# A change to a kernel

A Trainium2 kernel in raw Bass. Each change is traced through the code before it is run; then its result is given, and at the end why.

## The inputs

From the reference program:

~~~python
kernel_name = 'mk_xattn_ffn_d1_seqx_r4_284fc3'
~~~

The reference program's inputs, by name, type and shape:

~~~text
x: float32 [8, 256, 256]
ctx_1024: float32 [8, 120, 256]
L0_xattn_ln_m_g: float32 [256]
L0_xattn_ln_m_b: float32 [256]
L0_xattn_ln_l_g: float32 [256]
L0_xattn_ln_l_b: float32 [256]
L0_xattn_Wq: float32 [256, 1024]
L0_xattn_Wkv: float32 [256, 2048]
L0_xattn_Wout: float32 [1024, 256]
L0_ffn_gate_w: float32 [256, 8]
L0_ffn_w1: float32 [8, 256, 1024]
L0_ffn_w3: float32 [8, 256, 1024]
L0_ffn_w2: float32 [8, 1024, 256]
~~~

## The kernel

This version passes the check below. Parts that the changes do not touch are left out, as marked.

~~~python
import concourse.bass as bass
from concourse import mybir
from contextlib import ExitStack
def cross_attention_then_routed_ffn(
    nc: bass.Bass,
    x: bass.AP,
    context: bass.AP,
    ln_m_g: bass.AP,
    ln_m_b: bass.AP,
    ln_l_g: bass.AP,
    ln_l_b: bass.AP,
    Wq: bass.AP,
# ... lines 13 to 19 left out
):
    fp32, fp32r, bf16 = mybir.dt.float32, mybir.dt.float32r, mybir.dt.bfloat16
    i32, u32 = mybir.dt.int32, mybir.dt.uint32
# ... lines 23 to 25 left out
    P = 128
    B, NQ, D = x.shape
    NCTX = context.shape[1]
    NKV = NCTX + NQ
    INNER = Wq.shape[1]
    DH = 64
    PAIRS = INNER // P
    DC = D // P
    QC = NQ // P
    KC = -(-NKV // P)
    KROWS = [min(P, NKV - P * c) for c in range(KC)]
    LNT = 1 + QC
    TPP = 2 * QC
    SCALE = DH ** -0.5
    HALF = INNER // 2
    EPS = 1e-5
    TOK = B * NQ // P
    E, _, F = w1.shape
    FC = F // P
    FH = F // 2
    TILES = (2 * B * NQ + E * P) // P
    SLOTS = TILES * P
    assert TILES % 2 == 0 and QC == 2 and DC == 2 and KC == 3 and PAIRS == 8
    PIECES = 6
    PW = DC * F // 2
    W3AT, W2AT, WCOLS = DC * F, 2 * DC * F, 2 * DC * F + FC * D
    x1_dram = nc.dram_tensor("x1_scratch", (TOK * P, D), fp32, kind="Internal").ap()
    xs_dram = nc.dram_tensor("slot_rows", (SLOTS, D), fp32, kind="Internal").ap()
    ys_dram = nc.dram_tensor("slot_outputs", (SLOTS, D), fp32, kind="Internal").ap()
    stack = ExitStack()
    sems = {}
    def sem(name):
        if name not in sems:
            sems[name] = stack.enter_context(nc.semaphore(name))
        return sems[name]
    with stack:
        def sb(name, shape, dt, ctx=stack):
            return ctx.enter_context(nc.sbuf_tensor(name, shape, dt))
        ident = sb("ident", [P, P], fp32)
        xn_all = sb("xn_all", [P, TOK, D], fp32)
        raw = sb("raw", [P, 2, PW], fp32)
# ... lines 67 to 73 left out
        attn = ExitStack()
        stage = sb("stage", [P, 4, 2048], fp32, attn)
        sb("stage_pad", [P, 4096], fp32, attn)
        wk_s = sb("wk_s", [P, 2, DC, INNER], fp32r, attn)
        wq_s = sb("wq_s", [P, 2, DC, INNER], fp32r, attn)
        wv_s = sb("wv_s", [P, 2, DC, INNER], fp32r, attn)
# ... lines 80 to 104 stand in the diff
        xnT = sb("xnT", [P, 2, DC, P], fp32)
        lg = sb("lg", [P, TOK, E], fp32)
        mx = sb("mx", [P, TOK], fp32)
# ... lines 108 to 119 left out
        before = sb("before", [P, E, E], fp32)
# ... lines 121 to 126 left out
        xg = sb("xg", [P, 2, D], fp32)
# ... lines 128 to 131 left out
        y_sb = sb("y_sb", [P, 2, D], fp32)
        yk = sb("yk", [P, 4, 2, D], fp32)
        xf = sb("xf", [P, 4, D], fp32)
        banks = [stack.enter_context(nc.psum_tensor(f"bank{n}", [P, 512], fp32)) for n in range(8)]
        PROJ, SCORE, TRANS, ACC, HEADS = banks[0:2], banks[2:4], banks[4:6], banks[6], banks[7]
        def wait(eng, s, value):
            if not (isinstance(value, int) and value <= 0):
                eng.wait_ge(s, value)
        def split_product(outp, stationary, moving, first, last, **kw):
            for n, (a, b) in enumerate(((0, 0), (0, 1), (1, 0))):
                ins = nc.tensor.matmul(outp, stationary(a), moving(b), start=first and n == 0,
                                       stop=last and n == 2, **kw)
            return ins
# ... lines 145 to 151 left out
        def step_items(b, q):
            b, q = b + q // PAIRS, q % PAIRS
            found = []
            for n, what in enumerate(ITEMS[q]):
                ahead = what[0] == "x" or what[:2] == ("v", 0) or (q == PAIRS - 1 and what in ("q", "k"))
                if not (isinstance(b, int) and b + ahead >= B):
                    found.append((b * OFFSET[PAIRS] + (AHEAD + OFFSET[q] + n), (AHEAD + OFFSET[q] + n) % 2,
                                  what, b + 1 if ahead else b))
            return found
# ... lines 161 to 200 stand in the diff
        xg_loaded, xg_trans, xg_hi, xg_ready = [sem(f"xg_loaded{n}") for n in range(2)], sem("xg_trans"), sem("xg_hi"), sem("xg_ready")
        h_done, silu_done, g_done = sem("h_done"), sem("silu_done"), sem("g_done")
        gT_done, gT_hi, gT_ready = sem("gT_done"), sem("gT_hi"), sem("gT_ready")
        y_done, y_copied, y_stored = sem("y_done"), sem("y_copied"), [sem(f"y_stored{n}") for n in range(2)]
# ... lines 205 to 208 left out
        x_rows = x.rearrange("b (c p) d -> b p c d", p=P)
        x1_rows = x1_dram.rearrange("(b c p) d -> b p c d", p=P, c=QC)
        xs_rows = xs_dram.rearrange("(t p) d -> t p d", p=P)
        ys_rows = ys_dram.rearrange("(t p) d -> t p d", p=P)
        out_rows = out.rearrange("b (c p) d -> (b c) p d", p=P)
# ... lines 214 to 232 stand in the diff
                         Wkv[:, 0:INNER].rearrange("(c p) n -> p c n", p=P)).then_inc(stage_loaded, 16)
            sp.dma_start(stage[:, 1, :].rearrange("p (c n) -> p c n", c=DC),
                         Wq.rearrange("(c p) n -> p c n", p=P)).then_inc(stage_loaded, 16)
            sp.dma_start(stage[:, 2, :].rearrange("p (c n) -> p c n", c=DC),
                         Wkv[:, INNER:2 * INNER].rearrange("(c p) n -> p c n", p=P)).then_inc(stage_loaded, 16)
            sp.dma_start(stage[:, 3, :].rearrange("p (c n) -> p c n", c=PAIRS),
                         Wout.rearrange("(c p) n -> p c n", p=P)).then_inc(stage_loaded, 16)
            for n, vector in enumerate((ln_m_g, ln_m_b, ln_l_g, ln_l_b)):
# ... lines 241 to 246 stand in the diff
                load_xres(b + 1)
# ... lines 248 to 273 stand in the diff
                sp.dma_start(xf[:, i % 4, :], x1_tiles[i]).then_inc(xf_loaded[i % 4], 16)
                if i >= 2:
                    sp.wait_ge(out_ready, i - 1)
                    sp.dma_start(out_rows[i - 2], xf[:, (i - 2) % 4, :]).then_inc(out_stored[(i - 2) % 4], 16)
# ... lines 278 to 284 left out
        def _(pool):
            nc.gpsimd.memset(xin[:, 0, :], 0.0).then_inc(consts, 1)
            nc.gpsimd.memset(ident[:, :], 0.0).then_inc(consts, 1)
# ... lines 288 to 316 stand in the diff
                    pool.sem_inc(turns_taken, 1)
                    nc.gpsimd.tensor_copy(kvT[:, 0, d, :], kvT_f[:, d, :]).then_inc(kvT_ready, 1)
# ... lines 319 to 335 stand in the diff
                                    base=0, pattern=[[1, E], [-1, E]], channel_multiplier=0).then_inc(consts, 1)
            pool.wait_ge(xs_zeroed, 16)
            pool.wait_ge(routed, 1)
# ... lines 339 to 351 left out
            for i in range(TOK):
                wait(pool, out_ready, i - 3)
                for k in range(2):
                    nc.gpsimd.indirect_dma_start(
                        out=yk[:, i % 4, k, :], out_offset=None, in_=ys_dram,
# ... lines 357 to 399 stand in the diff
            def xg_split(t, par):
                act.wait_ge(xg_trans, t + 1)
# ... lines 402 to 409 stand in the diff
                    for half in range(2):
                        act.wait_ge(gT_done, 2 * (t - 1) + half + 1)
                        wait(act, y_done, t - 1)
                        nc.scalar.activation(gT[:, 0, 4 * half:4 * half + 4, :],
                                             banks[4 + half][:, :].rearrange("p (c n) -> p c n", c=4),
                                             ACT.Copy).then_inc(gT_hi, 1)
                if tile_on(t):
                    for half in range(2):
                        act.wait_ge(h_done, 4 * t + 2 * half + 1)
# ... lines 419 to 424 stand in the diff
                at = [0]
                def link(ins):
                    at[0] += 1
# ... lines 428 to 494 stand in the diff
                    wait(dve, kvT_ready, 2 * DC * b)
# ... lines 496 to 518 stand in the diff
                dve.wait_ge(exp_done, TPP * (s + 1))
                wait(dve, o_ready, s)
                nc.vector.reciprocal(rinv[:, :], rowsum[:, par, :]).then_inc(rinv_done, 1)
# ... lines 522 to 524 left out
                nc.vector.tensor_tensor(o_sb[:, :, :].rearrange("p c (h d) -> p (c h) d", h=2),
                                        HEADS[:, 0:QC * P].rearrange("p (j d) -> p j d", d=DH),
                                        rinv[:, :].rearrange("p (j o) -> p j o", o=1).broadcast_to([P, TPP, DH]),
                                        ALU.mult).then_inc(o_ready, 1)
# ... lines 529 to 563 stand in the diff
                nc.vector.tensor_copy(xnT[:, i % 2, :, :], PROJ[i % 2][:, 0:D].rearrange("p (c n) -> p c n", c=DC)
# ... lines 565 to 571 stand in the diff
                for m in shape[1:]:
                    n *= m
# ... lines 574 to 606 left out
            shape = [P, E, steps_of]
# ... lines 608 to 611 left out
            shape = [P, E, E]
# ... lines 613 to 622 left out
            shape = [P, TILES, E - 1]
# ... lines 624 to 657 left out
            for i in range(TOK):
# ... lines 659 to 664 left out
                v.scalar_tensor_tensor(x_i, yk[:, i % 4, 1, :], w_top[:, 1, i:i + 1], x_i,
                                       ALU.mult, ALU.add).then_inc(out_ready, 1)
# ... lines 667 to 674 stand in the diff
                    for d in range(DC):
                        ins = split_product(PROJ[bank][:, 0:NKV - lo], lambda a: w[:, a, d, cols],
                                            lambda a: kvT[:, a, d, lo:NKV], d == 0, d == DC - 1)
                elif what[0] == "x":
                    d = what[2]
                    pe.wait_ge(z_ready, b + 1)
                    for n_tile in range(LNT):
                        rows = NCTX if n_tile == 0 else P
                        at = 0 if n_tile == 0 else NCTX + (n_tile - 1) * P
                        ins = T.transpose(PROJ[bank][:, at:at + rows], z[0:rows, n_tile, d * P:(d + 1) * P],
                                          ident[0:rows, 0:rows])
                else:
                    half, c = what[1], what[2]
                    rows = slice(c * P, c * P + KROWS[c])
                    for d in range(DC):
                        ins = split_product(PROJ[bank][0:KROWS[c], :], lambda a: kvT[:, a, d, rows],
                                            lambda a: wv_s[:, a, d, half * HALF:(half + 1) * HALF],
                                            d == 0, d == DC - 1)
# ... lines 693 to 704 stand in the diff
                c, h, par = j // 2, j % 2, q % 2
                if j == 0:
                    pe.wait_ge(qk_ready, 2 * (s + 1))
                wait(pe, exp_done, t - 1)
                rows = slice(h * DH, (h + 1) * DH)
                split_product(SCORE[j % 2][:, 0:NKV], lambda a: qT[rows, par, a, c * P:(c + 1) * P],
                              lambda a: kT[rows, par, a, :], True, True).then_inc(scores_done, 1)
# ... lines 712 to 720 stand in the diff
                s = b * PAIRS + q
                bb, p = b + q // PAIRS, q % PAIRS
                h = j % 2
# ... lines 724 to 734 stand in the diff
                for c in range(QC):
                    ins = T.transpose(HEADS[:, (QC + c) * P:(QC + c + 1) * P], o_sb[:, c, :], ident[:, :])
# ... lines 737 to 747 left out
                ins.then_inc(wout_done, 1)
            def step(b, q):
# ... lines 750 to 760 stand in the diff
                    if prev:
                        transpose_probs(b, q - 1, j)
                        if j >= 1:
                            probs_times_v(b, q - 1, j - 1)
                    if last and j == 2:
# ... lines 766 to 779 stand in the diff
                                   start=d == 0, stop=d == DC - 1)
                ins.then_inc(gates_done, 1)
# ... lines 782 to 792 left out
            cols = both[:, :, :].rearrange("p i e -> p (i e)")
# ... lines 794 to 809 left out
            def hidden(t, par, w):
                for half in range(2):
                    for m in range(2):
# ... lines 813 to 816 left out
                        for d in range(DC):
                            at = m * W3AT + d * F + half * FH
# ... lines 819 to 829 left out
            def expert_out(t, w):
                pe.wait_ge(gT_ready, 2 * (t + 1))
                wait(pe, y_copied, t)
                for n in range(FC):
                    at = W2AT + n * D
# ... lines 835 to 865 left out
    shape = arrays["in_x"].shape
# ... lines 867 to 870 left out
~~~

## The check

Each version is built for the chip and then run in the instruction-level simulator with its race detector on. The run must end, and the outputs must be finite and agree with the reference within bounds. A version can fail by a data race, a semaphore race, a deadlock, NaN or inf, wrong values, a read of memory that it has not written, or a refusal by the build. The simulator fills memory that was never written with NaN and refuses most reads of bytes that still belong to an earlier tile.

## Change 1, to the kernel above

~~~diff
--- before.py
+++ after.py
@@ -80,25 +80,25 @@
         wo_s = sb("wo_s", [P, 2, PAIRS, D], fp32r, attn)
         qT = sb("qT", [P, 2, 2, NQ], fp32r, attn)
         kT = sb("kT", [P, 2, 2, NKV], fp32r, attn)
-        probs = sb("probs", [P, 2, TPP, KC * P], fp32, attn)
-        probsT = sb("probsT", [P, TPP, KC, P], fp32, attn)
-        v_sb = sb("v_sb", [P, KC, INNER], fp32, attn)
+        probs = sb("probs", [P, TPP, KC * P], fp32, attn)
+        probsT = sb("probsT", [P, 2, 2, KC, P], fp32r, attn)
+        v_s = sb("v_s", [P, 2, KC, INNER], fp32r, attn)
         kvT_f = sb("kvT_f", [P, DC, NKV], fp32, attn)
         kvT = sb("kvT", [P, 2, DC, NKV], fp32r, attn)
         xin = sb("xin", [P, LNT, D], fp32, attn)
         z = sb("z", [P, LNT, D], fp32, attn)
-        xres = sb("xres", [P, QC, D], fp32, attn)
         x1 = sb("x1", [P, QC, D], fp32, attn)
         o_sb = sb("o_sb", [P, QC, P], fp32, attn)
         oT = sb("oT", [P, 2, QC * P], fp32r, attn)
         negmax = sb("negmax", [P, 2, TPP], fp32, attn)
         rowsum = sb("rowsum", [P, 2, TPP], fp32, attn)
         rinv = sb("rinv", [P, TPP], fp32, attn)
-        stats = sb("stats", [P, LNT, 6], fp32, attn)
-        mv = sb("mv", [P, LNT, 2], fp32, attn)
-        nve = sb("nve", [P, LNT], fp32, attn)
-        nt = sb("nt", [P, LNT], fp32, attn)
-        rstd = sb("rstd", [P, LNT], fp32, attn)
+        stats = sb("stats", [P, 2, LNT, 6], fp32, attn)
+        mv = sb("mv", [P, 2, LNT, 2], fp32, attn)
+        nve = sb("nve", [P, 2, LNT], fp32, attn)
+        nt = sb("nt", [P, 2, LNT], fp32, attn)
+        rstd = sb("rstd", [P, 2, LNT], fp32, attn)
+        three_halves = sb("three_halves", [P, LNT], fp32, attn)
         attn.close()
         W = sb("W", [P, 2, 2, WCOLS], fp32r)
         zero = sb("zero", [P, D], fp32)
@@ -161,40 +161,41 @@
         FIRST_X = [(d, d % 2, ("x", 0, d), 0) for d in range(DC)]
         FIRST_QKV = [(DC + n, (DC + n) % 2, what, 0) for n, what in enumerate(["q", "k"] + [("v", 0, c) for c in range(KC)])]
         def steps(eng, step):
-            step(0, 0)
-            step(0, 1)
+            for q in range(3):
+                step(0, q)
             with eng.Fori(0, B - 1) as b:
-                for q in range(2, PAIRS + 2):
+                for q in range(3, PAIRS + 3):
                     step(b, q)
-            for q in range(2, PAIRS + 2):
+            for q in range(3, PAIRS + 3):
                 step(B - 1, q)
         def stage_on(b, q, lag):
             return not (isinstance(b, int) and not 0 <= b * PAIRS + q - lag < B * PAIRS)
         def tile_steps(eng, step):
             for t in range(3):
                 step(t, t % 2, t // 2)
-            with eng.Fori(1, TILES // 2 - 1) as i:
+            with eng.Fori(1, TILES // 2 - 2) as i:
                 step(2 * i + 1, 1, i)
                 step(2 * i + 2, 0, i + 1)
-            step(TILES - 1, 1, TILES // 2 - 1)
-            step(TILES, 0, TILES // 2)
+            for t in range(TILES - 3, TILES + 1):
+                step(t, t % 2, t // 2)
         def tile_on(t):
             return not (isinstance(t, int) and not 0 <= t < TILES)
-        xin_loaded, xin_free = sem("xin_loaded"), sem("xin_free")
+        xin_loaded = sem("xin_loaded")
         xres_loaded, x1_stored = sem("xres_loaded"), sem("x1_stored")
+        seeds_ready, newton_step, z_mid = sem("seeds_ready"), sem("newton_step"), sem("z_mid")
         small_loaded, stage_loaded = sem("small_loaded"), sem("stage_loaded")
         w_hi, w_ready = sem("w_hi"), sem("w_ready")
         consts, turns_taken = sem("consts"), sem("turns_taken")
         prep_step, fin_step, route_step = sem("prep_step"), sem("fin_step"), sem("route_step")
         z_ready, affine_done, kvT_ready = sem("z_ready"), sem("affine_done"), sem("kvT_ready")
-        proj_done, proj_free = sem("proj_done"), sem("proj_free")
-        qk_hi, qk_ready, v_ready = sem("qk_hi"), sem("qk_ready"), sem("v_ready")
+        proj_done = sem("proj_done")
+        qk_hi, qk_ready, v_hi, v_ready = sem("qk_hi"), sem("qk_ready"), sem("v_hi"), sem("v_ready")
         scores_done, max_done, exp_done = sem("scores_done"), sem("max_done"), sem("exp_done")
-        trans_done, pt_act, pt_dve, av_done = sem("trans_done"), sem("pt_act"), sem("pt_dve"), sem("av_done")
+        trans_done, pT_hi, pT_ready, av_done = sem("trans_done"), sem("pT_hi"), sem("pT_ready"), sem("av_done")
         rinv_done, o_ready = sem("rinv_done"), sem("o_ready")
         oT_done, oT_hi, oT_ready, wout_done = sem("oT_done"), sem("oT_hi"), sem("oT_ready"), sem("wout_done")
-        x1_ready, xn_ready = sem("x1_ready"), sem("xn_ready")
-        raw_loaded, raw_hi, pieces_ready = [sem(f"raw_loaded{n}") for n in range(2)], sem("raw_hi"), sem("pieces_ready")
+        x1_ready, x1_seeds, xn_ready = sem("x1_ready"), sem("x1_seeds"), sem("xn_ready")
+        raw_loaded, hi_loaded, pieces_ready = [sem(f"raw_loaded{n}") for n in range(2)], sem("hi_loaded"), sem("pieces_ready")
         zero_set, xs_zeroed, scattered = sem("zero_set"), sem("xs_zeroed"), sem("scattered")
         xnT_done, xnT_ready, gates_done, lg_done = sem("xnT_done"), sem("xnT_ready"), sem("gates_done"), sem("lg_done")
         gate_exp, routed, both_ready, ranks_done = sem("gate_exp"), sem("routed"), sem("both_ready"), sem("ranks_done")
@@ -214,19 +215,31 @@
         x1_tiles = x1_dram.rearrange("(t p) d -> t p d", p=P)
         def zero_fill_source():
             return zero[:, :].rearrange("p (o d) -> p o d", o=1).broadcast_to([P, TILES, D])
+        def stage_of(n, w):
+            return stage[:, n, :].rearrange("p (c m) -> p c m", c=w.shape[2])
+        def raw_piece(e, n):
+            if n < 2 * DC:
+                return raw[:, n % 2, :], (w1, w3)[n // DC][e, (n % DC) * P:(n % DC + 1) * P, :]
+            return (raw[:, n % 2, :].rearrange("p (c d) -> p c d", d=D),
+                    w2[e, (n - 2 * DC) * FH:(n - 2 * DC + 1) * FH, :].rearrange("(c p) d -> p c d", p=P))
         @block.sync
         def _(sp):
             def load_xin(b):
-                wait(sp, xin_free, b)
+                wait(sp, z_mid, b)
                 sp.dma_start(xin[0:NCTX, 0, :], context[b]).then_inc(xin_loaded, 16)
                 sp.dma_start(xin[:, 1:LNT, :], x_rows[b]).then_inc(xin_loaded, 16)
             def load_xres(b):
                 if not isinstance(b, int):
                     sp.wait_ge(x1_stored, 16 * b)
-                sp.dma_start(xres[:, :, :], x_rows[b]).then_inc(xres_loaded, 16)
+                    sp.wait_ge(xn_ready, b)
+                sp.dma_start(x1[:, :, :], x_rows[b]).then_inc(xres_loaded, 16)
             def store_x1(b):
                 sp.wait_ge(x1_ready, 1 + b + 1)
                 sp.dma_start(x1_rows[b], x1[:, :, :]).then_inc(x1_stored, 16)
+            def load_raw(e):
+                for n in range(PIECES):
+                    wait(sp, pieces_ready, e * PIECES + n - 1)
+                    sp.dma_start(*raw_piece(e, n)).then_inc(raw_loaded[n % 2], 16)
             sp.wait_ge(consts, 1)
             load_xin(0)
             sp.dma_start(stage[:, 0, :].rearrange("p (c n) -> p c n", c=DC),
@@ -241,6 +254,7 @@
                 sp.dma_start(affine[:, n, :], vector.rearrange("(c p) -> p c", p=P), allow_slow_non_contiguous=True).then_inc(small_loaded, 16)
             sp.dma_start(gate_sb[:, :, :], gate_w.rearrange("(c p) e -> p c e", p=P)).then_inc(small_loaded, 16)
             load_xres(0)
+            load_raw(0)
             with sp.Fori(0, B - 1) as b:
                 load_xin(b + 1)
                 store_x1(b)
@@ -248,26 +262,8 @@
             store_x1(B - 1)
             sp.wait_ge(zero_set, 1)
             sp.dma_start(xs_dram.rearrange("(t p) d -> p t d", p=P), zero_fill_source()).then_inc(xs_zeroed, 16)
-            def load_slots(t, par):
-                if tile_on(t):
-                    wait(sp, xg_trans, t - 1)
-                    sp.dma_start(xg[:, par, :], xs_rows[t]).then_inc(xg_loaded[par], 16)
-            def store_y(t, par):
-                sp.wait_ge(y_copied, t + 1)
-                sp.dma_start(ys_rows[t], y_sb[:, par, :]).then_inc(y_stored[par], 16)
-            sp.wait_ge(scattered, 32 * TOK)
-            load_slots(0, 0)
-            load_slots(1, 1)
-            def step(t, par):
-                load_slots(t + 2 if not isinstance(t, int) or t + 2 < TILES else TILES, par)
-                if not isinstance(t, int) or t >= 1:
-                    store_y(t - 1, 1 - par)
-            step(0, 0)
-            with sp.Fori(0, TILES // 2 - 2) as i:
-                step(2 * i + 1, 1)
-                step(2 * i + 2, 0)
-            for t in range(TILES - 3, TILES + 1):
-                step(t, t % 2)
+            with sp.Fori(1, E) as e:
+                load_raw(e)
             for i in range(TOK):
                 wait(sp, out_ready, i - 3)
                 wait(sp, out_stored[i % 4], 16 * (i // 4))
@@ -288,29 +284,58 @@
             pool.wait_ge(consts, 2)
             nc.gpsimd.affine_select(out=ident[:, :], in_=ident[:, :], compare_op=ALU.not_equal, fill=1.0,
                                     base=0, pattern=[[-1, P]], channel_multiplier=1).then_inc(consts, 1)
-            nc.gpsimd.memset(probs[:, :, :, NKV:KC * P], 0.0).then_inc(consts, 1)
-            def load_piece(e, n):
-                if n < 2 * DC:
-                    src = (w1, w3)[n // DC][e, (n % DC) * P:(n % DC + 1) * P, :]
-                    dst = raw[:, n % 2, :]
-                else:
-                    src = w2[e, (n - 2 * DC) * FH:(n - 2 * DC + 1) * FH, :].rearrange("(c p) d -> p c d", p=P)
-                    dst = raw[:, n % 2, :].rearrange("p (c d) -> p c d", d=D)
-                pool.dma_start(dst, src).then_inc(raw_loaded[n % 2], 16)
+            nc.gpsimd.memset(probs[:, :, NKV:KC * P], 0.0).then_inc(consts, 1)
             def split_expert(e):
+                for n, w in enumerate((w1, w3)):
+                    pool.dma_start(W[:, e % 2, 0, n * W3AT:(n + 1) * W3AT].rearrange("p (c f) -> p c f", c=DC),
+                                   w[e].rearrange("(c p) f -> p c f", p=P)).then_inc(hi_loaded, 16)
+                pool.dma_start(W[:, e % 2, 0, W2AT:WCOLS].rearrange("p (c d) -> p c d", c=FC),
+                               w2[e].rearrange("(c p) d -> p c d", p=P)).then_inc(hi_loaded, 16)
+                pool.wait_ge(hi_loaded, 48 * (e + 1))
                 for n in range(PIECES):
                     k = e * PIECES + n
                     cols = slice(n * PW, (n + 1) * PW)
                     pool.wait_ge(raw_loaded[n % 2], 16 * (k // 2 + 1))
-                    nc.gpsimd.tensor_copy(W[:, e % 2, 0, cols], raw[:, n % 2, :]).then_inc(raw_hi, 1)
-                    pool.wait_ge(raw_hi, k + 1)
                     nc.gpsimd.tensor_tensor(W[:, e % 2, 1, cols], raw[:, n % 2, :], W[:, e % 2, 0, cols],
                                             ALU.subtract).then_inc(pieces_ready, 1)
-                    if k + 2 < E * PIECES:
-                        pool.wait_ge(pieces_ready, k + 1)
-                        load_piece((k + 2) // PIECES, (k + 2) % PIECES)
-            load_piece(0, 0)
-            load_piece(0, 1)
+            NEWTON = 12
+            POOL_STEPS = 2 * NEWTON + 2 + NEWTON + 1
+            def newton(link, k, n):
+                y, t = rstd[:, k, 0:n], nt[:, k, 0:n]
+                for _ in range(3):
+                    link(nc.gpsimd.tensor_tensor(t, y, y, ALU.mult))
+                    link(nc.gpsimd.tensor_tensor(t, t, nve[:, k, 0:n], ALU.mult))
+                    link(nc.gpsimd.tensor_tensor(t, t, three_halves[:, 0:n], ALU.add))
+                    link(nc.gpsimd.tensor_tensor(y, y, t, ALU.mult))
+            def pool_chain(start):
+                at = [0]
+                def link(ins):
+                    at[0] += 1
+                    ins.then_inc(newton_step, 1)
+                    pool.wait_ge(newton_step, start + at[0])
+                return link
+            def centred(outp, inp, k, n, op):
+                by = mv[:, k, 0:n, 0] if op == ALU.subtract else rstd[:, k, 0:n]
+                return nc.gpsimd.tensor_tensor(outp, inp, by.unsqueeze(2).broadcast_to([P, n, D]), op)
+            def prepare(b, start):
+                link = pool_chain(start)
+                pool.wait_ge(seeds_ready, 2 * b + 1)
+                newton(link, 0, LNT)
+                link(centred(z[:, :, :], xin[:, :, :], 0, LNT, ALU.subtract))
+                centred(z[:, :, :], z[:, :, :], 0, LNT, ALU.mult).then_inc(z_mid, 1)
+                pool.wait_ge(seeds_ready, 2 * b + 2)
+                newton(link, 0, QC)
+                link(centred(z[:, 1:LNT, :], z[:, 1:LNT, :], 0, QC, ALU.subtract))
+                centred(z[:, 1:LNT, :], z[:, 1:LNT, :], 0, QC, ALU.mult).then_inc(z_ready, 1)
+            def finish_batch(b, start):
+                link = pool_chain(start)
+                pool.wait_ge(x1_seeds, b + 1)
+                newton(link, 1, QC)
+                rows = xn_all[:, bass.ds(b * QC, QC), :]
+                pool.sem_inc(turns_taken, 1)
+                link(centred(rows, x1[:, :, :], 1, QC, ALU.subtract))
+                pool.sem_inc(turns_taken, 1)
+                centred(rows, rows, 1, QC, ALU.mult).then_inc(xn_ready, 1)
             def split_kvT(b):
                 for d in range(DC):
                     pool.wait_ge(affine_done, 2 * DC * b + 2 * (d + 1))
@@ -319,17 +344,24 @@
                     pool.wait_ge(kvT_ready, 2 * DC * b + 2 * d + 1)
                     nc.gpsimd.tensor_tensor(kvT[:, 1, d, :], kvT_f[:, d, :], kvT[:, 0, d, :],
                                             ALU.subtract).then_inc(kvT_ready, 1)
+            nc.gpsimd.memset(three_halves[:, :], 1.5).then_inc(consts, 1)
+            pool.wait_ge(consts, 5)
+            prepare(0, 0)
             split_kvT(0)
             pool.wait_ge(w_ready, 4)
             split_expert(0)
-            with pool.Fori(1, B) as b:
-                split_kvT(b)
-            pool.wait_ge(xn_ready, TOK)
+            FIRST = 2 * NEWTON + 2
+            with pool.Fori(0, B - 1) as b:
+                prepare(b + 1, POOL_STEPS * b + FIRST)
+                split_kvT(b + 1)
+                finish_batch(b, POOL_STEPS * b + 2 * FIRST)
+            finish_batch(B - 1, POOL_STEPS * (B - 1) + FIRST)
+            pool.wait_ge(xn_ready, B)
             nc.gpsimd.memset(zero[:, :], 0.0).then_inc(zero_set, 1)
             nc.gpsimd.iota(iota_i[:, :], pattern=[[1, TILES]], base=0, channel_multiplier=0).then_inc(consts, 1)
             nc.gpsimd.memset(ones[:, :], 1.0).then_inc(consts, 1)
             nc.gpsimd.memset(before[:, :, :], 1.0).then_inc(consts, 1)
-            pool.wait_ge(consts, 7)
+            pool.wait_ge(consts, 8)
             nc.gpsimd.affine_select(out=tri[:, :], in_=ones[:, :], compare_op=ALU.is_gt, fill=0.0, base=0,
                                     pattern=[[1, P]], channel_multiplier=-1).then_inc(consts, 1)
             nc.gpsimd.affine_select(out=before[:, :, :], in_=before[:, :, :], compare_op=ALU.is_gt, fill=0.0,
@@ -357,43 +389,51 @@
                         in_offset=bass.IndirectOffsetOnAxis(ap=slot_of[:, k, i:i + 1], axis=0)).then_inc(yk_gathered[i % 4], 16)
         @block.scalar
         def _(act):
-            def q_or_k_hi(n, bank, what, x_pair, par):
+            def proj_hi(n, bank, what, par):
                 act.wait_ge(proj_done, n + 1)
                 if what == "q":
                     nc.scalar.activation(qT[:, par, 0, :], PROJ[bank][:, 0:NQ], ACT.Copy, scale=SCALE).then_inc(qk_hi, 1)
+                elif what[0] == "v":
+                    half, c = what[1], what[2]
+                    nc.scalar.activation(v_s[0:KROWS[c], 0, c, half * HALF:(half + 1) * HALF],
+                                         PROJ[bank][0:KROWS[c], :], ACT.Copy).then_inc(v_hi, 1)
                 else:
                     nc.scalar.activation(kT[:, par, 0, :], PROJ[bank][:, 0:NKV], ACT.Copy).then_inc(qk_hi, 1)
             for n, w in enumerate((wk_s, wq_s, wv_s, wo_s)):
                 act.wait_ge(stage_loaded, 16 * 4)
-                nc.scalar.activation(w[:, 0, :, :], stage[:, n, :].rearrange("p (c m) -> p c m", c=w.shape[2]),
-                                     ACT.Copy).then_inc(w_hi, 1)
-            for item in FIRST_QKV[0:2]:
-                q_or_k_hi(*item[:3], 0, 0)
+                nc.scalar.activation(w[:, 0, :, :], stage_of(n, w), ACT.Copy).then_inc(w_hi, 1)
+            for item in FIRST_QKV:
+                proj_hi(*item[:3], 0)
             act.wait_ge(consts, 4)
             def step(b, q):
                 s = b * PAIRS + q
+                items = step_items(b, q)
+                if stage_on(b, q, -1):
+                    wait(act, scores_done, TPP * s)
+                    for item in items[0:2]:
+                        proj_hi(*item[:3], (q + 1) % 2)
                 if stage_on(b, q, 2):
                     act.wait_ge(oT_done, s - 1)
                     act.wait_ge(wout_done, 1 + s - 2)
                     nc.scalar.activation(oT[:, 0, :], HEADS[:, QC * P:2 * QC * P], ACT.Copy).then_inc(oT_hi, 1)
-                if stage_on(b, q, -1):
-                    wait(act, scores_done, TPP * s)
-                    for item in step_items(b, q)[0:2]:
-                        q_or_k_hi(*item[:3], s, (q + 1) % 2)
                 for j in range(TPP):
+                    if stage_on(b, q, 1):
+                        t = (s - 1) * TPP + j
+                        act.wait_ge(trans_done, t + 1)
+                        wait(act, av_done, t - 1)
+                        nc.scalar.activation(probsT[:, j % 2, 0, :, :],
+                                             TRANS[j % 2][:, 0:KC * P].rearrange("p (c n) -> p c n", c=KC),
+                                             ACT.Copy).then_inc(pT_hi, 1)
                     if stage_on(b, q, 0):
                         t = s * TPP + j
                         act.wait_ge(max_done, t + 1)
-                        wait(act, trans_done, t - 7)
-                        nc.scalar.activation(probs[:, q % 2, j, 0:NKV], SCORE[j % 2][:, 0:NKV], ACT.Exp,
+                        wait(act, trans_done, t - 3)
+                        nc.scalar.activation(probs[:, j, 0:NKV], SCORE[j % 2][:, 0:NKV], ACT.Exp,
                                              bias=negmax[:, q % 2, j:j + 1],
                                              accum_out=rowsum[:, q % 2, j:j + 1]).then_inc(exp_done, 1)
-                    if stage_on(b, q, 1) and j % 2 == 0:
-                        t = (s - 1) * TPP + j
-                        act.wait_ge(trans_done, t + 1)
-                        wait(act, av_done, t - 3)
-                        nc.scalar.activation(probsT[:, j, :, :], TRANS[0][:, 0:KC * P].rearrange("p (c n) -> p c n", c=KC),
-                                             ACT.Copy).then_inc(pt_act, 1)
+                for item in items[2:]:
+                    if item[2][0] == "v":
+                        proj_hi(*item[:3], 0)
             steps(act, step)
             act.wait_ge(lg_done, 1)
             nc.scalar.activation(ex[:, :, :], lg[:, :, :], ACT.Exp).then_inc(gate_exp, 1)
@@ -402,8 +442,22 @@
                 wait(act, h_done, 4 * (t - 1))
                 nc.scalar.activation(xgT[:, par, 0, :, :], HEADS[:, 0:D].rearrange("p (c n) -> p c n", c=DC),
                                      ACT.Copy).then_inc(xg_hi, 1)
+            def load_slots(t, par):
+                if tile_on(t):
+                    wait(act, xg_trans, t - 1)
+                    act.dma_start(xg[:, par, :], xs_rows[t]).then_inc(xg_loaded[par], 16)
+            def store_y(t, par):
+                act.wait_ge(y_copied, t + 1)
+                act.dma_start(ys_rows[t], y_sb[:, par, :]).then_inc(y_stored[par], 16)
+            act.wait_ge(scattered, 32 * TOK)
+            load_slots(0, 0)
+            load_slots(1, 1)
             xg_split(0, 0)
             def tile_step(t, par, u):
+                if not (isinstance(t, int) and t < 2):
+                    store_y(t - 2, par)
+                if not (isinstance(t, int) and t + 2 >= TILES):
+                    load_slots(t + 2, par)
                 if tile_on(t + 1):
                     xg_split(t + 1, 1 - par)
                 if tile_on(t - 1):
@@ -419,6 +473,7 @@
                         wait(act, g_done, 2 * (t - 1) + half + 1)
                         nc.scalar.activation(act_h[:, half, :], banks[2 * half][:, :], ACT.Silu).then_inc(silu_done, 1)
             tile_steps(act, tile_step)
+            store_y(TILES - 1, 1)
         @block.vector
         def _(dve):
             def chain(s, start):
@@ -428,67 +483,55 @@
                     ins.then_inc(s, 1)
                     dve.wait_ge(s, start + at[0])
                 return link, at
-            def rsqrt(link, n):
-                y, ve, t = rstd[:, 0:n], nve[:, 0:n], nt[:, 0:n]
-                link(nc.vector.tensor_scalar(ve, mv[:, 0:n, 1], EPS, None, ALU.add))
-                link(nc.vector.tensor_scalar(t.bitcast(i32), ve.bitcast(i32), 1, None, ALU.logical_shift_right))
-                link(nc.vector.tensor_scalar(y.bitcast(i32), t.bitcast(i32), -1.0, float(0x5F3759DF), ALU.mult, ALU.add))
-                for _ in range(3):
-                    link(nc.vector.scalar_tensor_tensor(t, y, -0.5, y, ALU.mult, ALU.mult))
-                    link(nc.vector.tensor_tensor(t, t, ve, ALU.mult))
-                    link(nc.vector.scalar_tensor_tensor(y, t, 1.5, y, ALU.add, ALU.mult))
-            def moments(link, tiles):
-                for n, tile in enumerate(tiles):
-                    ins = nc.vector.bn_stats(stats[:, n, :], tile)
-                link(ins)
-                dve.sem_inc(turns_taken, 1)
-                for n in range(len(tiles)):
-                    ins = nc.vector.bn_aggr(mv[:, n, :], stats[:, n, :])
-                link(ins)
-            def normalise(outp, inp, n):
-                return nc.vector.tensor_scalar(outp, inp, mv[:, n, 0:1], rstd[:, n:n + 1], ALU.subtract, ALU.mult)
-            RSQRT, PREP, FIN = 12, 2 * (2 + 12) + 1, 2 + 12
-            def prepare(b):
-                link, at = chain(prep_step, b * PREP)
-                dve.wait_ge(xin_loaded, 32 * (b + 1))
-                moments(link, [xin[:, n, :] for n in range(LNT)])
-                rsqrt(link, LNT)
-                for n in range(LNT):
-                    ins = normalise(z[:, n, :], xin[:, n, :], n)
-                ins.then_inc(xin_free, 1)
-                dve.wait_ge(xin_free, b + 1)
-                moments(link, [z[:, n, :] for n in range(1, LNT)])
-                rsqrt(link, QC)
-                for n in range(QC):
-                    ins = normalise(z[:, 1 + n, :], z[:, 1 + n, :], n)
-                    if n == 0:
-                        link(ins)
-                ins.then_inc(z_ready, 1)
-                assert at[0] == PREP
-            def finish_batch(b):
+            def seed(stage, k, tiles, start, done):
+                n = len(tiles)
+                bits, half = nt[:, k, 0:n].bitcast(i32), nve[:, k, 0:n]
+                s = (prep_step, fin_step)[k]
+                if stage:
+                    dve.wait_ge(s, start + stage)
+                if stage == 0:
+                    for m, tile in enumerate(tiles):
+                        ins = nc.vector.bn_stats(stats[:, k, m, :], tile)
+                elif stage == 1:
+                    dve.sem_inc(turns_taken, 1)
+                    for m in range(n):
+                        ins = nc.vector.bn_aggr(mv[:, k, m, :], stats[:, k, m, :])
+                elif stage == 2:
+                    ins = nc.vector.tensor_scalar(half, mv[:, k, 0:n, 1], EPS, -0.5, ALU.add, ALU.mult)
+                elif stage == 3:
+                    ins = nc.vector.tensor_scalar(bits, half.bitcast(i32), 1, None, ALU.logical_shift_right)
+                else:
+                    ins = nc.vector.tensor_scalar(rstd[:, k, 0:n].bitcast(i32), bits, -1.0, float(0x5F3759DF + 0x3FC00000),
+                                                  ALU.mult, ALU.add)
+                ins.then_inc(done if stage == 4 else s, 1)
+            def prepare(b, stage):
+                if stage == 0:
+                    dve.wait_ge(xin_loaded, 32 * (b + 1))
+                if stage == 5:
+                    dve.wait_ge(z_mid, b + 1)
+                if stage < 5:
+                    seed(stage, 0, [xin[:, n, :] for n in range(LNT)], 8 * b, seeds_ready)
+                else:
+                    seed(stage - 5, 0, [z[:, n, :] for n in range(1, LNT)], 8 * b + 4, seeds_ready)
+            def add_attention(b):
                 dve.wait_ge(wout_done, 1 + PAIRS * (b + 1))
                 dve.wait_ge(xres_loaded, 16 * (b + 1))
-                nc.vector.tensor_tensor(x1[:, :, :], ACC[:, :].rearrange("p (c d) -> p c d", c=QC), xres[:, :, :],
+                nc.vector.tensor_tensor(x1[:, :, :], ACC[:, :].rearrange("p (c d) -> p c d", c=QC), x1[:, :, :],
                                         ALU.add).then_inc(x1_ready, 1)
-                dve.wait_ge(x1_ready, 1 + b + 1)
-                link, at = chain(fin_step, b * FIN)
-                moments(link, [x1[:, n, :] for n in range(QC)])
-                rsqrt(link, QC)
-                for n in range(QC):
-                    normalise(xn_all[:, b * QC + n, :], x1[:, n, :], n).then_inc(xn_ready, 1)
-                assert at[0] == FIN
+            def finish_batch(b, stage):
+                if stage == 0:
+                    dve.wait_ge(x1_ready, 1 + b + 1)
+                seed(stage, 1, [x1[:, n, :] for n in range(QC)], 4 * b, x1_seeds)
             def evacuate(n, bank, what, b, pair, par):
                 src = PROJ[bank]
                 if what == "q":
                     dve.wait_ge(qk_hi, 2 * pair + 1)
                     nc.vector.scalar_tensor_tensor(qT[:, par, 1, :], src[:, 0:NQ], SCALE, qT[:, par, 0, :],
                                                    ALU.mult, ALU.subtract).then_inc(qk_ready, 1)
-                    dve.wait_ge(qk_ready, 2 * pair + 1)
                 elif what == "k":
                     dve.wait_ge(qk_hi, 2 * pair + 2)
                     nc.vector.tensor_tensor(kT[:, par, 1, :], src[:, 0:NKV], kT[:, par, 0, :],
                                             ALU.subtract).then_inc(qk_ready, 1)
-                    dve.wait_ge(qk_ready, 2 * pair + 2)
                 elif what[0] == "x":
                     d = what[2]
                     dve.wait_ge(proj_done, n + 1)
@@ -496,23 +539,21 @@
                     for lo, hi, g in ((0, NCTX, 0), (NCTX, NKV, 2)):
                         nc.vector.tensor_scalar(kvT_f[:, d, lo:hi], src[:, lo:hi], affine[:, g, d:d + 1],
                                                 affine[:, g + 1, d:d + 1], ALU.mult, ALU.add).then_inc(affine_done, 1)
-                    dve.wait_ge(affine_done, 2 * DC * b + 2 * (d + 1))
                 else:
                     half, c = what[1], what[2]
-                    dve.wait_ge(proj_done, n + 1)
-                    nc.vector.tensor_copy(v_sb[0:KROWS[c], c, half * HALF:(half + 1) * HALF],
-                                          src[0:KROWS[c], :]).then_inc(v_ready, 1)
-                    dve.wait_ge(v_ready, 2 * KC * b + KC * half + c + 1)
-                nc.vector.sem_inc(proj_free, 1)
+                    dve.wait_ge(v_hi, 2 * KC * b + KC * half + c + 1)
+                    cols = slice(half * HALF, (half + 1) * HALF)
+                    nc.vector.tensor_tensor(v_s[0:KROWS[c], 1, c, cols], src[0:KROWS[c], :], v_s[0:KROWS[c], 0, c, cols],
+                                            ALU.subtract).then_inc(v_ready, 1)
+            for stage in range(10):
+                prepare(0, stage)
             dve.sem_inc(x1_ready, 1)
-            prepare(0)
             dve.wait_ge(small_loaded, 16 * 5)
             for item in FIRST_X:
                 evacuate(*item, 0, 0)
             for n, w in enumerate((wk_s, wq_s, wv_s, wo_s)):
                 dve.wait_ge(w_hi, n + 1)
-                nc.vector.tensor_tensor(w[:, 1, :, :], stage[:, n, :].rearrange("p (c m) -> p c m", c=w.shape[2]),
-                                        w[:, 0, :, :], ALU.subtract).then_inc(w_ready, 1)
+                nc.vector.tensor_tensor(w[:, 1, :, :], stage_of(n, w), w[:, 0, :, :], ALU.subtract).then_inc(w_ready, 1)
             for item in FIRST_QKV:
                 evacuate(*item, 0, 0)
             def heads_out(s, par):
@@ -529,35 +570,44 @@
             def step(b, q):
                 s = b * PAIRS + q
                 items = step_items(b, q)
+                more = not (isinstance(b, int) and b == B - 1)
+                for item in items[0:2]:
+                    evacuate(*item, s + 1, (q + 1) % 2)
                 if stage_on(b, q, 2):
                     dve.wait_ge(oT_hi, s - 1)
                     nc.vector.tensor_tensor(oT[:, 1, :], HEADS[:, QC * P:2 * QC * P], oT[:, 0, :],
                                             ALU.subtract).then_inc(oT_ready, 1)
-                for item in items:
-                    if item[2] in ("q", "k"):
-                        evacuate(*item, s + 1, (q + 1) % 2)
                 for j in range(TPP):
                     if stage_on(b, q, 0):
                         dve.wait_ge(scores_done, s * TPP + j + 1)
                         nc.vector.tensor_reduce(negmax[:, q % 2, j:j + 1], SCORE[j % 2][:, 0:NKV], AX, ALU.max,
                                                 negate=True).then_inc(max_done, 1)
-                    if stage_on(b, q, 1) and j % 2 == 1:
+                    if stage_on(b, q, 1):
                         t = (s - 1) * TPP + j
-                        dve.wait_ge(trans_done, t + 1)
-                        wait(dve, av_done, t - 3)
-                        nc.vector.tensor_copy(probsT[:, j, :, :], TRANS[1][:, 0:KC * P].rearrange("p (c n) -> p c n", c=KC)
-                                              ).then_inc(pt_dve, 1)
+                        dve.wait_ge(pT_hi, t + 1)
+                        nc.vector.tensor_tensor(probsT[:, j % 2, 1, :, :],
+                                                TRANS[j % 2][:, 0:KC * P].rearrange("p (c n) -> p c n", c=KC),
+                                                probsT[:, j % 2, 0, :, :], ALU.subtract).then_inc(pT_ready, 1)
+                    if q == 3 and more:
+                        prepare(b + 1, j)
+                    if q == 4 and more and j == 0:
+                        prepare(b + 1, 4)
+                    if q == 5 and more:
+                        prepare(b + 1, 5 + j)
+                    if q == 6 and more and j == 0:
+                        prepare(b + 1, 9)
+                    if q == PAIRS + 2:
+                        finish_batch(b, j)
                 if stage_on(b, q, 1):
                     heads_out(s - 1, (q + 1) % 2)
-                for item in items:
-                    if item[2] not in ("q", "k"):
-                        evacuate(*item, 0, 0)
-                if q == 3 and not (isinstance(b, int) and b == B - 1):
-                    prepare(b + 1)
+                for item in items[2:]:
+                    evacuate(*item, 0, 0)
                 if q == PAIRS + 1:
-                    finish_batch(b)
+                    add_attention(b)
+                if q == PAIRS + 2:
+                    finish_batch(b, TPP)
             steps(dve, step)
-            dve.wait_ge(xn_ready, TOK)
+            dve.wait_ge(xn_ready, B)
             for i in range(TOK):
                 dve.wait_ge(xnT_done, i + 1)
                 wait(dve, gates_done, i - 1)
@@ -565,7 +615,7 @@
                                       ).then_inc(xnT_ready, 1)
             link, _ = chain(route_step, 0)
             dve.wait_ge(gates_done, TOK)
-            dve.wait_ge(consts, 9)
+            dve.wait_ge(consts, 10)
             v = nc.vector
             def wide_as(shape):
                 n = 1
@@ -667,8 +717,15 @@
         @block.tensor
         def _(pe):
             T = nc.tensor
-            def project(n, bank, what, b, pair_in_batch):
-                wait(pe, proj_free, n - 1)
+            def copied(what, b, pair):
+                if what in ("q", "k"):
+                    return qk_ready, 2 * pair + 1 + (what == "k")
+                if what[0] == "x":
+                    return affine_done, 2 * DC * b + 2 * (what[2] + 1)
+                return v_ready, 2 * KC * b + KC * what[1] + what[2] + 1
+            def project(n, bank, what, b, pair_in_batch, left):
+                if left:
+                    pe.wait_ge(*left)
                 if what in ("q", "k"):
                     w, lo = (wq_s, NCTX) if what == "q" else (wk_s, 0)
                     cols = slice(pair_in_batch * P, (pair_in_batch + 1) * P)
@@ -693,12 +750,13 @@
                 ins.then_inc(proj_done, 1)
             pe.sem_inc(wout_done, 1)
             pe.wait_ge(consts, 3)
+            firsts = [copied(item[2], 0, 0) for item in FIRST_X + FIRST_QKV]
             for item in FIRST_X:
-                project(*item, 0)
+                project(*item, 0, None)
             pe.wait_ge(kvT_ready, 2 * DC)
-            for item in FIRST_QKV:
+            for n, item in enumerate(FIRST_QKV):
                 pe.wait_ge(w_ready, 2 if item[2] in ("q", "k") else 3)
-                project(*item, 0)
+                project(*item, 0, firsts[n])
             def scores(b, q, j):
                 s = b * PAIRS + q
                 t = s * TPP + j
@@ -712,9 +770,9 @@
             def transpose_probs(b, q, j):
                 s = b * PAIRS + q
                 pe.wait_ge(exp_done, s * TPP + j + 1)
-                wait(pe, (pt_act, pt_dve)[j % 2], 2 * s + j // 2)
+                wait(pe, pT_ready, s * TPP + j - 1)
                 for c in range(KC):
-                    ins = T.transpose(TRANS[j % 2][:, c * P:(c + 1) * P], probs[:, q % 2, j, c * P:(c + 1) * P],
+                    ins = T.transpose(TRANS[j % 2][:, c * P:(c + 1) * P], probs[:, j, c * P:(c + 1) * P],
                                       ident[:, :])
                 ins.then_inc(trans_done, 1)
             def probs_times_v(b, q, j):
@@ -724,11 +782,11 @@
                 if j == 0:
                     wait(pe, oT_ready, s)
                     pe.wait_ge(v_ready, 2 * KC * bb + (KC if p < PAIRS // 2 else 2 * KC))
-                pe.wait_ge((pt_act, pt_dve)[j % 2], 2 * s + j // 2 + 1)
+                pe.wait_ge(pT_ready, s * TPP + j + 1)
                 cols = slice(p * P + h * DH, p * P + (h + 1) * DH)
                 for c in range(KC):
-                    ins = T.matmul(HEADS[:, j * DH:(j + 1) * DH], probsT[0:KROWS[c], j, c, :], v_sb[0:KROWS[c], c, cols],
-                                   start=c == 0, stop=c == KC - 1)
+                    ins = split_product(HEADS[:, j * DH:(j + 1) * DH], lambda a: probsT[0:KROWS[c], j % 2, a, c, :],
+                                        lambda a: v_s[0:KROWS[c], a, c, cols], c == 0, c == KC - 1)
                 ins.then_inc(av_done, 1)
             def transpose_heads(s):
                 pe.wait_ge(o_ready, s + 1)
@@ -750,11 +808,17 @@
                 s = b * PAIRS + q
                 now, prev, last = stage_on(b, q, 0), stage_on(b, q, 1), stage_on(b, q, 2)
                 items = step_items(b, q)
+                if isinstance(s, int) and s == 0:
+                    before = firsts[-2:]
+                else:
+                    before = [copied(item[2], item[3], s) for item in step_items(b, q - 1)[-2:]]
+                lefts = before + [copied(item[2], item[3], s + 1) for item in items]
+                if q % PAIRS == PAIRS - 1 and items:
+                    pe.wait_ge(kvT_ready, 2 * DC * items[0][3] + 2 * DC)
+                for n, item in enumerate(items[0:2]):
+                    project(*item, (q + 1) % PAIRS, lefts[n])
                 if last:
                     transpose_heads(s - 2)
-                for item in items:
-                    if item[2] in ("q", "k"):
-                        project(*item, (q + 1) % PAIRS)
                 for j in range(TPP):
                     if now:
                         scores(b, q, j)
@@ -766,14 +830,11 @@
                         output_projection(b, q - 2)
                 if prev:
                     probs_times_v(b, q - 1, TPP - 1)
-                for item in items:
-                    if item[2] not in ("q", "k"):
-                        project(*item, 0)
-                        if item[2] == ("x", 0, DC - 1):
-                            pe.wait_ge(kvT_ready, 2 * DC * item[3] + 2 * DC)
+                for n, item in enumerate(items[2:]):
+                    project(*item, 0, lefts[2 + n])
             pe.wait_ge(w_ready, 4)
             steps(pe, step)
-            pe.wait_ge(xn_ready, TOK)
+            pe.wait_ge(xn_ready, B)
             def gate(i):
                 for d in range(DC):
                     ins = T.matmul(SCORE[0][:, i * E:(i + 1) * E], xnT[:, i % 2, d, :], gate_sb[:, d, :],
~~~

### Trace

1. Hunks in order.
- Buffers: `probs` loses its pair axis. `probsT` becomes fp32r, [2 slots, hi/lo, KC, P]. `v_sb` becomes the fp32r pair `v_s`. `xres` goes, with its data in `x1`. The statistics gain a context index, and `three_halves` is new.
- `steps` peels 3 and `tile_steps` peels one pair more. Semaphores `xin_free`, `proj_free`, `pt_act`, `pt_dve`, `raw_hi` go. `z_mid`, `seeds_ready`, `newton_step`, `v_hi`, `pT_hi`, `pT_ready`, `x1_seeds`, `hi_loaded` come.
- SP loads residuals into `x1` and all `raw` pieces, and no longer moves slots.
- Pool loads the hi halves of `W` by DMA, then does Newton steps, centring and scaling.
- ACT takes the hi part of v and every probsT copy, plus the slot loads and y stores.
- DVE does seeds in stages and the lo parts. PE waits on evacuation counts and multiplies probabilities by v as a split product.

2. Expert weights. F = 1024 (gT has 8 chunks), so PW = 1024 and WCOLS = 6144. The hi DMAs fill 0:2048, 2048:4096, 4096:6144. Pieces 0 to 5 cover columns n*1024 with the same (c, f) or (c, d) order. An fp32 to float32r DMA is a cast, which the Trainium skill's DMA page allows on GpSimd only, and it is `pool.dma_start`. Three DMAs share `hi_loaded`, but the wait is for the full 48*(e+1), so no partial count is trusted. `W[:, 0]` is 49152 bytes, exactly `stage` plus `stage_pad`, and is entered after `w_ready` 4. The waits around later `split_expert` calls are left out. Whether the cast rounds as ACT does is not shown; the subtraction still takes whatever hi holds.

3. Can `load_raw(0)` block SP? Piece k waits `pieces_ready` k-1, so piece 5 waits 4. Pool reaches those after `prepare(0)`, `split_kvT(0)` and `w_ready` 4; xin, stage and small loads were all issued earlier on SP. Piece k-2 has then been read, and each `raw_loaded` has one DMA in flight. For e = 1, n = 0 the wait is 5, n = 1 is 6. No circle.

4. Seed arithmetic. `half` = -0.5*(var+eps). Its bits are 0x80000000 plus the ve bits minus 0x00800000. A logical shift by one gives (ve>>1) + 0x3FC00000. The constant adds exactly 0x3FC00000, leaving 0x5F3759DF - (ve>>1). Rounding at this size is some 256 units, about 3e-5 of a mantissa, and three Newton steps absorb it. `t*nve + 1.5` with nve = -ve/2 is the right iteration. The skill states that logical shifts are exact on raw bits.

5. Pool counts. Newton links 12. `prepare` links 12+1+12+1 = 26 = FIRST; `finish_batch` links 13; POOL_STEPS = 39. Trip 0: prepare starts at 26, finish at 52, end 65. Trip 1 starts at 39+26 = 65. The last finish starts at 39(B-1)+26. Each dependent Pool instruction has a wait, which covers the warning about separate Q7 cores. `consts`: xin, ident, select, probs, three_halves = 5; then 8, then 10. All match.

6. Statistics on DVE. Stages 0 to 3 add 4 to `prep_step`, and stage 4 signals `seeds_ready`; starts 8b and 8b+4 fit. Could round two overwrite `mv` under Pool? Stage 5 waits `z_mid` b+1, whose instruction follows the linked reader of `mv` and itself reads `rstd`. `load_xin(b+1)` on `z_mid` b+1 comes after both readers of xin. `for stage in range(10)` makes `stage` local to the DVE function, but the weights go through `stage_of`, defined outside. That holds.

7. `x1` as residual. `load_xres(b+1)` waits `x1_stored` 16(b+1) and `xn_ready` b+1. Pool reads x1 before that increment, and DVE's bn_stats precedes `x1_seeds`. DVE adds at q = 9 and finishes at q = 10. SP's next xin load follows, and DVE first wants it at q = 3 of the next trip. Pool's order prepare(b+1), split_kvT(b+1), finish(b) agrees with DVE's 3-6, then end of 6, then 10.

8. PE projections. ITEMS is left out. x must follow step 6's q and k, since kvT has one buffer, and precede step 7's, so it sits at the end of step 6. There `z_ready` needs DVE stage 9, issued at q = 6, j = 0, and PE passed that score earlier. Step 7 waits kvT_ready at its start; DVE's x evacuation ends step 6. `lefts[n]` is the item two earlier. Step (0,0), item index 7, waits `firsts[5]`, same bank. For q = 10 in the loop the new third peeled step could trip an "ahead" item only if ITEMS[2] held one, which the kvT argument rules out for x; for v half 0, pair 3 of the old batch would still need it.

9. Probabilities. Exp t waits trans_done t-3, so t-4 in the same slot has been read. Transpose t waits pT_ready t-1, so DVE has read t-2 in that bank. ACT waits av_done t-1 before reusing `probsT[j % 2]`, and DVE reads the bank only after `pT_hi`. For j = 2: PE did av j = 0 in iteration 1, so ACT can go on. `v_s` half 1 is written after av of pair 7, earlier on PE, and ACT waits `proj_done`. No PSUM bank sees two engines at once. ACT and DVE on HEADS remain fenced by `wait(pe, oT_ready, s)`.

10. q/k order. ACT waits scores_done TPP*s before overwriting the buffer of pair s-1. PE projects pair s+1 before scores(s), whose operands came one step earlier. Removed DVE waits have no same-engine reader left behind.

11. Tiles. The loop covers t = 3 to TILES-4 and the tail TILES-3 to TILES. Loads reach TILES-1 at t = TILES-3; stores t-2, then TILES-1 with parity 1. Store t-2 waits y_copied t-1. DVE's tile body is left out; expert_out(t-2) needs gT of t-2, which ACT made in step t-1, so ACT owes nothing further on the printed lines.

12. The xf loads lose the `scattered` wait. SP gets there only after pieces_ready E*6-2, past Pool's `xn_ready` B, so the overlaid attention bytes are finished. Tiles of the last batch still wait out_ready i-3. No printed `x1_stored` wait covers that last store, and the old printed SP lines had none either; the wait, if any, is in left-out lines.

13. Space. Per partition `v_s` adds 12288 bytes, `probs` and `xres` give back 6144 and 2048, so growth is near 4 KiB. Some allocation lines are left out, so the total cannot be formed.

14. Weighing. No printed count, slot or bank disagrees. Remaining risks are the space total, the float32r DMA cast and the unseen x1_stored order. The riskiest new access is the residual load into `x1`, closed by `sp.wait_ge(xn_ready, b)` with the `x1_stored` wait. The forecast is a pass.

Verdict before the run: it passes the check (chance of passing: 77 in 100).

### Result

The version passed the check.

## Why change 1 passed

A near version deadlocked:

~~~text
DeadlockException: Deadlock detected!
simulate(): machine quiescent with 39 timeline(s) still parked — deadlock:
  core 0 I-1105: parked on SemWait { wait: SyncWait { sync_type: semaphore, id: 125, ant_name: Some("max_done"), wait_mode: sem_ge_reg, wait_value: None, wait_reg: Some("Activation_tmp_1101") }, receive_overhead_ns: 4 }
  core 0 I-2087: parked on SemWait { wait: SyncWait { sync_type: semaphore, id: 100, ant_name: Some("xin_loaded"), wait_mode: sem_ge_reg, wait_value: None, wait_reg: Some("DVE_tmp_2084") }, receive_overhead_ns: 7 }
[cut]
~~~

From that version to this one (the hunks that bear on the fault; 4 others are left out):

~~~diff
--- before.py
+++ after.py
@@ -181,5 +181,5 @@
         def tile_on(t):
             return not (isinstance(t, int) and not 0 <= t < TILES)
-        xin_loaded, xin_free = sem("xin_loaded"), sem("xin_free")
+        xin_loaded = sem("xin_loaded")
         xres_loaded, x1_stored = sem("xres_loaded"), sem("x1_stored")
         seeds_ready, newton_step, z_mid = sem("seeds_ready"), sem("newton_step"), sem("z_mid")
@@ -226,5 +226,5 @@
         def _(sp):
             def load_xin(b):
-                wait(sp, xin_free, b)
+                wait(sp, z_mid, b)
                 sp.dma_start(xin[0:NCTX, 0, :], context[b]).then_inc(xin_loaded, 16)
                 sp.dma_start(xin[:, 1:LNT, :], x_rows[b]).then_inc(xin_loaded, 16)
~~~

The easiest place to break is the reuse of `xin`, because the change moves its last reader from DVE to Pool. The old `ins.then_inc(xin_free, 1)` stood in DVE's `prepare`, which is gone.

The signal is now `z_mid`. Pool increments it on the scaling instruction, after the linked `centred(z[:, :, :], xin[:, :, :], 0, LNT, ALU.subtract)`. That subtraction follows `seeds_ready`, hence also DVE's `bn_stats` of `xin`. `wait(sp, z_mid, b)` therefore both orders the reload after its readers and can be met.

The near version kept `wait(sp, xin_free, b)`. Nothing increments `xin_free` there: this version no longer defines the name, and the shown differences remove no increment of it. `load_xin(0)` skips its wait, but in the first loop trip `load_xin(b + 1)` waits for 1 for ever. `xin_loaded` then stays at 32, while DVE's `prepare(b + 1, 0)` at `q == 3` needs 64.

The message shows this DVE wait parked on `xin_loaded` by register. The wait on `max_done`, with an `Activation_tmp` register, follows because DVE makes no further maxima. The SP entry itself is not among the printed ones. The rule, a wait needs an increment that can reach it, comes from the code.

The trace in hindsight. The forecast was right. Step 6 decided it: `load_xin(b+1)` waits `z_mid` b+1, after both readers of `xin`. It did not say that the old `xin_free` increment had vanished, though step 1 listed the name as gone, and step 14 ranked the `x1` reload as riskier.

Recounted: 26 and 13 Pool links, 39 in all; last raw wait 6E-2; growth 4096 bytes plus 144 for statistics and `three_halves`.

Steps 8 and 9 rest partly on the left-out `ITEMS`, steps 2, 11 and 12 on other left-out lines. The pass settles the space total and the build's acceptance of the casting DMA, and shows that the simulator found no race over the last `x1` store. It does not settle the last of these on a chip.

To carry over. When a buffer's last reader moves to another engine and its "free" semaphore is replaced, check that every wait on the old name moved too, and that the new increment follows all readers of the buffer.
